# A change to a kernel

A Trainium2 kernel in raw Bass. Each change is traced through the code before it is run; then its result is given, and at the end why.

## The inputs

From the reference program:

~~~python
kernel_name = 'mk_decoder_preln_d2_seqx_r4_218c71'
~~~

The reference program's inputs, by name, type and shape:

~~~text
x: float32 [16, 256, 256]
ctx_1024: float32 [16, 256, 256]
fside_Bx1xSxS2_0: float32 [16, 1, 256, 256]
L0_attn_Wq: float32 [16, 256, 64]
L0_attn_Wk: float32 [16, 256, 64]
L0_attn_Wv: float32 [16, 256, 64]
L0_attn_Wo: float32 [16, 64, 256]
L0_attn_bq: float32 [16, 64]
L0_attn_bk: float32 [16, 64]
L0_attn_bv: float32 [16, 64]
L0_attn_bo: float32 [256]
L0_xattn_Wq: float32 [1024, 256]
L0_xattn_Wk: float32 [1024, 256]
L0_xattn_Wv: float32 [1024, 256]
L0_xattn_Wo: float32 [256, 1024]
L0_ffn_norm_weight: float32 [256]
L0_ffn_gate_w: float32 [8, 256]
L0_ffn_w1: float32 [8, 512, 256]
L0_ffn_b1: float32 [8, 512]
L0_ffn_w2: float32 [8, 256, 512]
L0_ffn_b2: float32 [8, 256]
L1_attn_w_qkv: float32 [768, 256]
L1_attn_w_out: float32 [256, 256]
L1_xattn_Wq: float32 [256, 256]
L1_xattn_bq: float32 [256]
L1_xattn_Wk: float32 [256, 256]
L1_xattn_bk: float32 [256]
L1_xattn_Wv: float32 [256, 256]
L1_xattn_bv: float32 [256]
L1_ffn_w_q: float32 [256, 512]
L1_ffn_w_k: float32 [256, 512]
L1_ffn_w_gate: float32 [256, 64]
L1_ffn_value_experts: float32 [8, 8, 256, 64]
L1_ffn_output_experts: float32 [8, 8, 64, 256]
~~~

## The kernel

This version passes the check below. Parts that the changes do not touch are left out, as marked.

~~~python
from contextlib import ExitStack
import concourse.bass as bass
from concourse import mybir
ALU = mybir.AluOpType
ACT = mybir.ActivationFunctionType
F32 = mybir.dt.float32
F32R = mybir.dt.float32r
X = mybir.AxisListType.X
P = 128
D = 256
DC = D // P
S = 256
# ... lines 13 to 35 left out
def lagged(b, s, d, steps):
    back = s - d
    at = back % steps
    over = (at - back) // steps
    if isinstance(b, int):
        n = b * steps + back
        if n < 0 or n >= B * steps:
            return None
        return n, at, b - over
    return b * steps + back, at, (b - over if over else b)
# ... lines 46 to 140 left out
def attention(nc, c, tag, pieces, w, load_next, cross=False, causal=False, bias=None, bo=None):
# ... lines 142 to 144 left out
    with ExitStack() as ctx:
# ... lines 146 to 223 left out
        def _(pe):
# ... lines 225 to 275 left out
            def turn(g, s):
                for j in range(2):
                    pe.wait_ge(normed, 2 * g + j + 1)
                    if late(g, 1):
                        pe.wait_ge(prT_ready, 2 * g + j - 1)
                    for i in range(ST):
                        for t in range(i + 1 if causal else ST):
                            last = nc.tensor.transpose(ps_t[j][:, t * S + i * P:t * S + (i + 1) * P],
                                                       pr[:, 2 * (s % 4) + j, i, t * P:(t + 1) * P], c.ident[:])
                    last.then_inc(turned, 1)
# ... lines 286 to 306 left out
            def slot(b, s):
# ... lines 308 to 313 left out
                if at := lagged(b, s, 3, PAIRS):
                    turn(at[0], at[1])
# ... lines 316 to 322 left out
        def _(dve):
# ... lines 324 to 357 left out
            def row_max(g, s, j):
                dve.wait_ge(scored, 2 * g + j + 1)
                if late(g, 1):
                    dve.wait_ge(exped, 2 * g + j - 1)
                dve.sem_inc(c.waited, 1)
                for i in range(ST):
                    n = (i + 1) * P if causal else S
                    add = c.causal[:, (ST - 1 - i) * P:(ST - 1 - i) * P + n] if causal else mask[:, i, :]
                    last = nc.vector.tensor_tensor_reduce(sm[:, j, i, 0:n], ps_s[j][:, i * S:i * S + n], add, -1.0,
                                                          3.0e38, ALU.add, ALU.min, nmx[:, j, i:i + 1])
                last.then_inc(maxed, 1)
# ... lines 369 to 413 left out
            def slot(b, s):
# ... lines 415 to 424 left out
                if at := lagged(b, s, 1, PAIRS):
                    if at[1] == 0 and cross:
                        take_mask(at[2])
                    row_max(at[0], at[1], 0)
                    row_max(at[0], at[1], 1)
# ... lines 430 to 529 left out
def experts(nc, c, tag, pieces, w1, w2, gate_w, b1, b2, norm_w, load_next):
    E, FC, LAST = 8, 4, 1
    with ExitStack() as ctx:
# ... lines 533 to 545 left out
        one = sb("one", [P, 2, ST, E])
# ... lines 547 to 668 left out
        def _(dve):
# ... lines 670 to 706 left out
            def best(b, r):
# ... lines 708 to 713 left out
                chosen(nc.vector.tensor_tensor(one[:, r], eq[:], pick[:].unsqueeze(2).broadcast_to([P, ST, E]),
                                               ALU.is_equal), b, k + 4)
            def strike_best(b):
                chosen(nc.vector.scalar_tensor_tensor(logits[:], one[:, 0], NEG_MIN, logits[:], ALU.mult, ALU.add), b, 6)
            def take_diff(b):
                chosen(nc.vector.tensor_tensor(diff[:], top[:, 1, :], top[:, 0, :], ALU.subtract), b, 12)
            def weigh(b):
# ... lines 721 to 729 left out
                for r in range(2):
                    nc.vector.tensor_tensor(part[:, r], one[:, r], wt[:, r, :].unsqueeze(2).broadcast_to([P, ST, E]),
# ... lines 732 to 768 left out
            def slot(b, s):
                now = lagged(b, s, 0, E)
# ... lines 771 to 774 left out
                if now:
                    split_h(now[0], s, (0, 1))
# ... lines 777 to 781 left out
                if now:
                    split_h(now[0], s, (2, 3))
# ... lines 784 to 839 left out
def small_heads(nc, c, tag, w_qk, w_v, load_next, softmax, bq=None, bk=None, bv=None, w_out=None):
    STEPS, J, HD, W = 4, 4, 16, 32
    V_LAG = 3 if softmax else 2
    B_LAG = V_LAG + 1
    LAST = B_LAG if softmax else B_LAG + 2
    SW = ST * S if softmax else 3 * P
    def step_heads(wide, s):
        return wide[:, (s // 2) * P:(s // 2 + 1) * P].rearrange("p (j t e) -> p j t e", j=J, t=2)[:, :, s % 2, :]
    with ExitStack() as ctx:
# ... lines 849 to 857 left out
        vp = sb("vp", [P, STEPS, ST, J, W])
        wT = sb("wT", [P, 2, J, SW])
        zT = sb("zT", [P, 2, S])
        den = sb("den", [P, ST, J])
        inv = sb("inv", [P, ST, J])
        if softmax:
            ctx_stage = sb("ctx_stage", [P, DC, S])
            ctxT = sb("ctxT", [P, DC, S])
            nmx = sb("nmx", [P, J, ST])
            pr = sb("pr", [P, J, ST, S])
            o = sb("o", [P, ST, J, HD])
# ... lines 869 to 874 left out
        ps_s = [ps(f"ps_s{j}") for j in range(J)]
# ... lines 876 to 910 left out
        def _(sp):
            if not softmax:
# ... lines 913 to 931 left out
        if not softmax:
# ... lines 933 to 953 left out
        def _(pe):
            c.wait_weights(pe, tag)
            src = ctxT if softmax else xnT
# ... lines 957 to 965 left out
            def project(g, s, b):
                if s == 0:
                    pe.wait_ge(xnT_ready, b + 1)
                    if softmax:
                        pe.wait_ge(ctx_ready, b + 1)
                if s == 1:
                    pe.wait_ge(qk_ready, 2 * b + 1)
                    for i in range(ST):
                        for dc in range(DC):
                            last = nc.tensor.matmul(ps_p[:, i * D:(i + 1) * D], src[:, dc, i * P:(i + 1) * P],
                                                    w_v[:, dc, :], start=(dc == 0), stop=(dc == DC - 1))
                    last.then_inc(v_ps, 1)
                if s == 2:
                    pe.wait_ge(v_taken, b + 1)
                if s % 2 == 0:
                    for w in range(2):
                        for dc in range(DC):
                            last = nc.tensor.matmul(ps_p[:, w * S:(w + 1) * S], w_qk[:, s // 2, w, dc, :],
                                                    (xnT if w == 0 else src)[:, dc, :], start=(dc == 0), stop=(dc == DC - 1))
                    last.then_inc(proj, 1)
            def scores(g, s):
                pe.wait_ge(split_ready, g + 1)
                if late(g, 1):
                    if softmax:
                        pe.wait_ge(exped, J * g)
                    else:
                        pe.wait_ge(w_even, 2 * g)
                        pe.wait_ge(w_odd, 2 * g)
                for i in range(ST):
                    for j in range(J):
                        rows = slice(32 * j, 32 * j + 32)
                        still = split[rows, s % 2, i * P:(i + 1) * P]
                        if softmax:
                            last = nc.tensor.matmul(ps_s[j][:, i * S:(i + 1) * S], still, qk[rows, s // 2, 1, :],
                                                    start=True, stop=True)
                        else:
                            last = nc.tensor.matmul(ps_s[j][:, i * S:(i + 1) * S - i * P], still,
                                                    qk[rows, s // 2, 0, i * P:S], start=True, stop=True)
                        if i == ST - 1:
                            last.then_inc(scored, 1)
            def turn(g, s, j):
                pe.wait_ge(exped, J * g + j + 1)
                if late(g, 1) or j >= 2:
                    pe.wait_ge((w_even, w_odd)[j % 2], 2 * g + j // 2)
                for i in range(ST):
                    for t in range(ST):
                        last = nc.tensor.transpose(ps_t[j % 2][:, t * S + i * P:t * S + (i + 1) * P],
                                                   pr[:, j, i, t * P:(t + 1) * P], c.ident[:])
                last.then_inc(turned, 1)
            def values(g, s):
                pe.wait_ge(v_ready, g + 1)
                pe.wait_ge(w_even, 2 * g + 2)
                pe.wait_ge(w_odd, 2 * g + 2)
                if late(g, 1):
                    pe.wait_ge(zT_ready, g)
                    pe.wait_ge(o_ready, g)
                for t in range(ST):
                    q0 = 0 if softmax else t * P
                    for j in range(J):
                        last = nc.tensor.matmul(ps_z[W * j:W * (j + 1), q0:S], vp[:, s, t, j, :],
                                                wT[:, s % 2, j, t * S:t * S + S - q0], start=(t == 0), stop=(t == ST - 1),
                                                tile_position=(0, W * j))
                last.then_inc(z_done, 1)
            def back(g, s):
                pe.wait_ge(zT_ready, g + 1)
                for i in range(ST):
                    last = nc.tensor.transpose(ps_z[:, S + i * P:S + (i + 1) * P], zT[:, s % 2, i * P:(i + 1) * P], c.ident[:])
                last.then_inc(backed, 1)
            def turn_o(b):
                pe.wait_ge(o_ready, STEPS * b + STEPS)
                if late(b, 1):
                    pe.wait_ge(added, b)
                for dc in range(DC):
                    for i in range(ST):
                        last = nc.tensor.transpose(ps_t[0][:, dc * S + i * P:dc * S + (i + 1) * P],
                                                   o_all[:, i, dc * P:(dc + 1) * P], c.ident[:])
                last.then_inc(oT_ps, 1)
            def output(b):
                pe.wait_ge(oT_ready, b + 1)
                for i in range(ST):
                    for dc in range(DC):
                        last = nc.tensor.matmul(ps_t[0][:, i * D:(i + 1) * D], oT[:, dc, i * P:(i + 1) * P],
                                                w_out[:, dc, :], start=(dc == 0), stop=(dc == DC - 1))
                last.then_inc(out_ps, 1)
            def slot(b, s):
                if s == STEPS - 1 and (not isinstance(b, int) or b + 1 < B):
# ... lines 1052 to 1068 stand in the diff
            turn_x(0)
            run_steps(pe, STEPS, slot, LAST)
        @block.vector
        def _(dve):
            nc.vector.memset(vp[:], 0.0).then_inc(filled, 1)
            dve.wait_ge(filled, 1)
            nc.vector.memset(vp[:, :, :, :, HD:HD + 1], 1.0).then_inc(filled, 1)
            dve.wait_ge(root, 1)
            nc.vector.reciprocal(rstd[:], rstd[:]).then_inc(root, 1)
            dve.wait_ge(root, 2)
            dve.wait_ge(filled, 2)
            if not softmax:
                dve.wait_ge(keep_made, 3)
            c.wait_weights(dve, tag)
            def normalise(b):
                if late(b, 1):
                    dve.wait_ge(xnT_ps, b)
                for i in range(ST):
                    n = b * ST + i
                    last = nc.vector.tensor_scalar(xn[:, i, :], c.x[:, bass.ds(n, 1), :].rearrange("p a d -> p (a d)"),
                                                   c.mv[:, bass.ds(n, 1), 0:1].rearrange("p a d -> p (a d)"),
                                                   rstd[:, bass.ds(n, 1)], ALU.subtract, ALU.mult)
                last.then_inc(xn_ready, 1)
            def low_part(g, s, b):
                n = 2 * b + s // 2
                dve.wait_ge(proj, n + 1)
                if late(g, 1):
                    dve.wait_ge(qk_ready, n)
                nc.vector.tensor_scalar(low[:], ps_p[:], 0.0, None, ALU.min).then_inc(phi_s, 1)
            def features(g, s, b):
                n = 2 * b + s // 2
                dve.wait_ge(phi_s, 2 * n + 2)
                if late(g, STEPS):
                    dve.wait_ge(scored, J * g - 2 * J)
                nc.vector.scalar_tensor_tensor(qk[:, s // 2].rearrange("p w s -> p (w s)"), ps_p[:], 0.0, low[:],
                                               ALU.max, ALU.add).then_inc(qk_ready, 1)
            def fill_v(g, s, b):
                dve.wait_ge(v_taken, b + 1)
                if late(g, STEPS):
                    dve.wait_ge(z_done, g - STEPS + 1)
                for i in range(ST):
                    got = step_heads(v_all[:, i, :], s)
                    if bv is not None:
                        last = nc.vector.tensor_tensor(vp[:, s, i, :, 0:HD], got, step_heads(bv[:], s), ALU.add)
                    else:
                        last = nc.vector.tensor_copy(vp[:, s, i, :, 0:HD], got)
                last.then_inc(v_ready, 1)
            def apart(g, s, b):
                dve.wait_ge(qk_ready, 2 * b + s // 2 + 1)
                if late(g, 2):
                    dve.wait_ge(scored, J * g - J)
                nc.vector.tensor_scalar(split[:, s % 2, :], qk[:, s // 2, 0, :], c.half16[:, s % 2:s % 2 + 1], None,
                                        ALU.mult).then_inc(split_ready, 1)
            def row_max(g, s, j):
                dve.wait_ge(scored, J * g + j + 1)
                if late(g, 1):
                    dve.wait_ge(exped, J * g + j - J + 1)
                nc.vector.tensor_reduce(nmx[:, j, :], ps_s[j][:].rearrange("p (i s) -> p i s", i=ST), X, ALU.max,
                                        negate=True).then_inc(maxed, 1)
            def take_odd(g, s, j):
                dve.wait_ge(turned, J * g + j + 1)
                if late(g, 2):
                    dve.wait_ge(z_done, g - 1)
                nc.vector.tensor_copy(wT[:, s % 2, j, :], ps_t[1][:]).then_inc(w_odd, 1)
            def keep_past(g, s, j):
                dve.wait_ge(scored, J * g + j + 1)
                if late(g, 2):
                    dve.wait_ge(z_done, g - 1)
                nc.vector.tensor_tensor(wT[:, s % 2, j, :], ps_s[j][:, 0:SW], keep[:], ALU.mult).then_inc((w_even, w_odd)[j % 2], 1)
            def finish(g, s, b):
                z = ps_z[:, S:2 * S].rearrange("p (i j w) -> p i j w", i=ST, j=J)
                dve.wait_ge(backed, g + 1)
                nc.vector.tensor_scalar(den[:], z[:, :, :, HD:HD + 1].rearrange("p i j w -> p i (j w)"), 1e-6, None,
                                        ALU.max).then_inc(den_s, 1)
                dve.wait_ge(den_s, 2 * g + 1)
                nc.vector.reciprocal(inv[:], den[:]).then_inc(den_s, 1)
                dve.wait_ge(den_s, 2 * g + 2)
                if softmax:
                    if late(g, 1):
                        dve.wait_ge(added, g)
                    dst = lambda i: o[:, i]
                else:
                    if s == 0 and late(g, STEPS):
                        dve.wait_ge(oT_ps, b)
                    dst = lambda i: step_heads(o_all[:, i, :], s)
                for i in range(ST):
                    last = nc.vector.tensor_tensor(dst(i), z[:, i, :, 0:HD],
                                                   inv[:, i, :].unsqueeze(2).broadcast_to([P, J, HD]), ALU.mult)
                last.then_inc(o_ready, 1)
                if softmax:
                    dve.wait_ge(o_ready, g + 1)
                    xs = c.x[:, bass.ds(b * ST, ST), (s // 2) * P:(s // 2 + 1) * P].rearrange(
                        "p i (j t e) -> p i j t e", j=J, t=2)[:, :, :, s % 2, :]
                    nc.vector.tensor_tensor(xs, xs, o[:], ALU.add).then_inc(added, 1)
            def add_output(b):
                dve.wait_ge(out_ps, b + 1)
                xb = c.x[:, bass.ds(b * ST, ST), :].rearrange("p a d -> p (a d)")
                nc.vector.tensor_tensor(xb, xb, ps_t[0][:], ALU.add).then_inc(added, 1)
            def new_stats(b):
                dve.wait_ge(added, STEPS * b + STEPS if softmax else b + 1)
# ... lines 1169 to 1195 stand in the diff
                    if s == 1:
                        add_output(b - 2)
                    if s == 3:
                        new_stats(b - 2)
                if s == 1 and (not isinstance(b, int) or b + 1 < B):
                    normalise(b + 1)
            normalise(0)
            run_steps(dve, STEPS, slot, LAST)
            if w_out is not None:
                add_output(B - 1)
                new_stats(B - 1)
        @block.scalar
        def _(act):
            nc.scalar.activation(rstd[:], c.mv[:, :, 1:2].rearrange("p a d -> p (a d)"), ACT.Sqrt,
                                 bias=c.eps[:]).then_inc(root, 1)
            c.wait_weights(act, tag)
            def take_xT(b):
                act.wait_ge(xnT_ps, b + 1)
                nc.scalar.copy(xnT[:].rearrange("p c s -> p (c s)"), ps_p[:]).then_inc(xnT_ready, 1)
            def take_qk(g, s, b):
                if s % 2:
                    return
                n = 2 * b + s // 2
                if softmax:
                    act.wait_ge(proj, n + 1)
                    if late(g, STEPS):
                        act.wait_ge(scored, J * g - 2 * J)
                    for w, bias in enumerate((bq, bk)):
                        last = nc.scalar.activation(qk[:, s // 2, w, :], ps_p[:, w * S:(w + 1) * S], ACT.Identity,
                                                    bias=bias[:, s // 2:s // 2 + 1])
                    last.then_inc(qk_ready, 1)
                else:
                    act.wait_ge(phi_s, 2 * n + 1)
                    nc.scalar.activation(low[:], low[:], ACT.Exp).then_inc(phi_s, 1)
            def apart(g, s, b):
                act.wait_ge(qk_ready, 2 * b + s // 2 + 1)
                if late(g, 2):
                    act.wait_ge(scored, J * g - J)
                nc.scalar.mul(split[:, s % 2, :], qk[:, s // 2, 1, :], c.half16k[:, s % 2:s % 2 + 1]).then_inc(split_ready, 1)
            def take_v(b):
                act.wait_ge(v_ps, b + 1)
                if late(b, 1):
                    act.wait_ge(v_ready, STEPS * b)
                nc.scalar.copy(v_all[:].rearrange("p i d -> p (i d)"), ps_p[:]).then_inc(v_taken, 1)
            def exponentials(g, s, j):
                act.wait_ge(maxed, J * g + j + 1)
                if late(g, 1):
                    act.wait_ge(turned, J * g + j - J + 1)
                for i in range(ST):
                    last = nc.scalar.activation(pr[:, j, i, :], ps_s[j][:, i * S:(i + 1) * S], ACT.Exp, bias=nmx[:, j, i:i + 1])
                last.then_inc(exped, 1)
            def take_even(g, s, j):
                act.wait_ge(turned, J * g + j + 1)
                if late(g, 2):
                    act.wait_ge(z_done, g - 1)
                nc.scalar.copy(wT[:, s % 2, j, :], ps_t[0][:]).then_inc(w_even, 1)
            def take_z(g, s):
                act.wait_ge(z_done, g + 1)
                if late(g, 2):
                    act.wait_ge(backed, g - 1)
                nc.scalar.copy(zT[:, s % 2, :], ps_z[:, 0:S]).then_inc(zT_ready, 1)
            def slot(b, s):
# ... lines 1258 to 1271 stand in the diff
                    take_z(at[0], at[1])
                if not softmax and now:
                    apart(*now)
                if w_out is not None and (at := lagged(b, s, B_LAG + 1, STEPS)) and at[1] == STEPS - 1:
                    act.wait_ge(oT_ps, at[2] + 1)
                    if late(at[2], 1):
                        act.wait_ge(out_ps, at[2])
                    nc.scalar.copy(oT[:].rearrange("p c s -> p (c s)"), ps_t[0][:]).then_inc(oT_ready, 1)
            take_xT(0)
            run_steps(act, STEPS, slot, LAST)
def gated_heads(nc, c, tag, pieces, w_qk, w_gate, w_val, w_out, load_own):
    STEPS, E, HEADS, LAST = 4, 8, 8, 5
    K = 4
    AHEAD = 3
    with ExitStack() as ctx:
        sb = lambda name, shape, dt=F32: ctx.enter_context(nc.sbuf_tensor(f"{tag}_{name}", shape, dt))
        ps = lambda name: ctx.enter_context(nc.psum_tensor(f"{tag}_{name}", [P, 512], F32))
        sem = lambda name: ctx.enter_context(nc.semaphore(f"{tag}_{name}"))
        rstd = sb("rstd", [P, TILES])
        xn = sb("xn", [P, ST, D])
        xnT = sb("xnT", [P, DC, S])
        xs = [sb(f"xs{n}", [P, DC, S], F32R) for n in range(2)]
        rev = sb("rev", [P, ST * HEADS, E])
        gate = sb("gate", [P, ST * HEADS, E])
        eq = sb("eq", [P, ST * HEADS, E])
        best = sb("best", [P, ST * HEADS])
        gm = sb("gm", [P, ST * HEADS, E])
        gm_step = sb("gm_step", [P, STEPS, ST, 2, E])
        gm_late = sb("gm_late", [P, STEPS, ST, 2, E])
        qT = sb("qT", [P, 2, 2, S])
        kT = sb("kT", [P, 2, S])
        gv = sb("gv", [P, 2, E, 64])
        v = sb("v", [P, STEPS, ST, P])
        keys = lambda i: slice(i * P, i * P + (i + 1) * P)
        sm = sb("sm", [P, 2, 3 * P])
        nmx = sb("nmx", [P, 2, ST])
        pr = sb("pr", [P, 4, 3 * P])
        sums = sb("sums", [P, 4, ST])
        inv = sb("inv", [P, 4, ST])
        prT = sb("prT", [P, 4, 3 * P])
        zT = sb("zT", [P, 2, S])
        z = sb("z", [P, ST, P])
        zg = sb("zg", [P, 2, E, 64])
        zgT = [sb(f"zgT{n}", [P, 2, 4, P], F32R) for n in range(2)]
        x_sum = sb("x_sum", [P, ST, D])
        ps_qk, ps_s, ps_t, ps_g, ps_z, ps_out = (ps(n) for n in ("ps_qk", "ps_s", "ps_t", "ps_g", "ps_z", "ps_out"))
        ps_v = [ps("ps_v0"), ps("ps_v1")]
        root = sem("root")
        xn_ready = sem("xn_ready")
        xnT_ps = sem("xnT_ps")
        xnT_ready = sem("xnT_ready")
        xs_round = sem("xs_round")
        xs_ready = sem("xs_ready")
        gate_ps = sem("gate_ps")
        gate_exp = sem("gate_exp")
        pick_s = sem("pick_s")
        piece = sem("piece")
        kept = sem("kept")
        proj = sem("proj")
        q_ready = sem("q_ready")
        v_ps = sem("v_ps")
        v_gated = sem("v_gated")
        v_ready = sem("v_ready")
        scored = sem("scored")
        maxed = sem("maxed")
        exped = sem("exped")
        inverted = sem("inverted")
        normed = sem("normed")
        turned = sem("turned")
        prT_ready = sem("prT_ready")
        z_done = sem("z_done")
        zT_ready = sem("zT_ready")
        backed = sem("backed")
        z_ready = sem("z_ready")
        zg_ready = sem("zg_ready")
        zg_ps = sem("zg_ps")
        zgT_round = sem("zgT_round")
        zgT_ready = sem("zgT_ready")
        out_ps = sem("out_ps")
        x_in = sem("x_in")
# ... lines 1352 to 1392 left out
        def _(pe):
# ... lines 1394 to 1440 left out
            def turn(g, s, j):
                pe.wait_ge(normed, 2 * g + j + 1)
                if late(g, 1) or j:
                    pe.wait_ge(prT_ready, 2 * g + j)
                for i in range(ST):
                    for t in range(i + 1):
                        last = nc.tensor.transpose(ps_t[:, t * S + i * P:t * S + (i + 1) * P],
                                                   pr[:, 2 * (s % 2) + j, (i + t) * P:(i + t + 1) * P], c.ident[:])
                last.then_inc(turned, 1)
# ... lines 1450 to 1460 left out
            def back(g, s):
                pe.wait_ge(zT_ready, g + 1)
                for i in range(ST):
                    last = nc.tensor.transpose(ps_z[:, S + i * P:S + (i + 1) * P], zT[:, s % 2, i * P:(i + 1) * P], c.ident[:])
                last.then_inc(backed, 1)
# ... lines 1466 to 1487 left out
            def slot(b, s):
                now, one, two = (lagged(b, s, d, STEPS) for d in range(3))
                five = lagged(b, s, 5, STEPS)
                if now:
                    if s == 0:
                        gates(b)
                    project(now[0], s)
                if at := lagged(b, s, 4, STEPS):
                    back(at[0], at[1])
                for k in range(K):
                    if now:
                        project_v(now[0], s, k, b)
                    if k % 2 == 0 and one:
                        scores(one[0], one[1], k // 2)
                    if k % 2 and two:
                        turn(two[0], two[1], k // 2)
                    if five:
                        turn_zg(five[0], five[1], k, b + 1 if now else B)
# ... lines 1506 to 1516 left out
        def _(dve):
# ... lines 1518 to 1574 left out
            def row_max(g, s, j):
                dve.wait_ge(scored, 2 * g + j + 1)
                if late(g, 1):
                    dve.wait_ge(exped, 2 * g + j - 1)
                dve.sem_inc(c.waited, 1)
                for i in range(ST):
                    n = (i + 1) * P
                    add = c.causal_min[:, (ST - 1 - i) * P:(ST - 1 - i) * P + n]
                    last = nc.vector.tensor_tensor_reduce(sm[:, j, keys(i)], ps_s[:, i * S:i * S + n], add, -1.0,
                                                          3.0e38, ALU.add, ALU.min, nmx[:, j, i:i + 1])
                last.then_inc(maxed, 1)
# ... lines 1586 to 1616 left out
            def slot(b, s):
                now, one, five = (lagged(b, s, d, STEPS) for d in (0, 1, 5))
# ... lines 1619 to 1621 left out
                if now and s == 0:
                    choose(b)
                for k in range(K):
# ... lines 1625 to 1628 left out
                    if now:
                        if k == 0:
                            cut_piece(now[0], s)
                        gate_v(now[0], s, k)
                    if one and k % 2 == 0:
                        row_max(one[0], one[1], k // 2)
                    if five:
                        rest_zgT(five[0], k)
                    if now:
                        sum_v(now[0], s, k)
                    if one and k % 2:
                        norm(one[0], one[1], k // 2)
# ... lines 1641 to 1656 left out
        def _(act):
# ... lines 1658 to 1705 left out
            def slot(b, s):
                now, one, two, five = (lagged(b, s, d, STEPS) for d in (0, 1, 2, 5))
                if now:
                    if s == 0:
                        take_gates(b)
                    take_qk(now[0], s)
                for k in range(K):
                    if two and k % 2:
                        take_prT(two[0], two[1], k // 2)
                    if five:
                        take_zgT(five[0], k)
                    if one and k % 2 == 0:
                        exponentials(one[0], one[1], k // 2)
# ... lines 1719 to 1767 left out
def program(nc, dram, mid, out):
# ... lines 1769 to 1773 left out
    with ExitStack() as ctx:
# ... lines 1775 to 1870 left out
        with ExitStack() as room:
# ... lines 1872 to 1874 left out
            small_heads(nc, c, "l1", l1_qk, l1_v, load_c1, softmax=False, w_out=l1_out)
            small_heads(nc, c, "c1", c1["qk"], c1["v"], load_val, softmax=True, bq=c1["bq"], bk=c1["bk"], bv=c1["bv"])
# ... lines 1877 to 1897 left out
~~~

## The check

Each version is built for the chip and then run in the instruction-level simulator with its race detector on. The run must end, and the outputs must be finite and agree with the reference within bounds. A version can fail by a data race, a semaphore race, a deadlock, NaN or inf, wrong values, a read of memory that it has not written, or a refusal by the build. The simulator fills memory that was never written with NaN and refuses most reads of bytes that still belong to an earlier tile.

## Change 1, to the kernel above

~~~diff
--- before.py
+++ after.py
@@ -1052,17 +1052,23 @@
                     turn_x(b + 1)
                 if at := lagged(b, s, 0, STEPS):
                     project(*at)
-                if at := lagged(b, s, B_LAG, STEPS):
+                if not softmax and (at := lagged(b, s, B_LAG, STEPS)):
                     back(at[0], at[1])
                 if w_out is not None and (at := lagged(b, s, B_LAG + 1, STEPS)) and at[1] == STEPS - 1:
                     turn_o(at[2])
+                two = lagged(b, s, 2, STEPS) if softmax else None
+                for j in range(J // 2):
+                    if two:
+                        turn(two[0], two[1], j)
                 if at := lagged(b, s, 1, STEPS):
                     scores(at[0], at[1])
-                for j in range(J):
-                    if softmax and (at := lagged(b, s, 2, STEPS)):
-                        turn(at[0], at[1], j)
+                for j in range(J // 2, J):
+                    if two:
+                        turn(two[0], two[1], j)
                 if at := lagged(b, s, V_LAG, STEPS):
                     values(at[0], at[1])
+                if softmax and (at := lagged(b, s, B_LAG, STEPS)):
+                    back(at[0], at[1])
                 if w_out is not None:
                     if (at := lagged(b, s, B_LAG + 2, STEPS)) and at[1] == STEPS - 1:
                         output(at[2])
@@ -1169,27 +1175,34 @@
                 batch_stats(nc, dve, c, stats, b)
             def slot(b, s):
                 now, one = lagged(b, s, 0, STEPS), lagged(b, s, 1, STEPS)
-                if one:
-                    fill_v(*one)
-                if not softmax and now and s % 2 == 0:
-                    low_part(*now)
+                two = lagged(b, s, 2, STEPS) if softmax else None
                 ended = lagged(b, s, B_LAG, STEPS)
-                if ended and not softmax:
-                    finish(*ended)
-                for j in range(J):
+                if softmax:
+                    if two:
+                        take_odd(two[0], two[1], 1)
+                    for j in range(J):
+                        if one:
+                            row_max(one[0], one[1], j)
+                    if two:
+                        take_odd(two[0], two[1], 3)
+                    if now:
+                        apart(*now)
+                    if ended:
+                        finish(*ended)
                     if one:
-                        if softmax:
-                            row_max(one[0], one[1], j)
-                        else:
+                        fill_v(*one)
+                else:
+                    if one:
+                        fill_v(*one)
+                    if now and s % 2 == 0:
+                        low_part(*now)
+                    if ended:
+                        finish(*ended)
+                    for j in range(J):
+                        if one:
                             keep_past(one[0], one[1], j)
-                    if ended and softmax and j == 0:
-                        finish(*ended)
-                    if not softmax and now and s % 2 == 0 and j == 0:
-                        features(*now)
-                    if softmax and j % 2 and (at := lagged(b, s, 2, STEPS)):
-                        take_odd(at[0], at[1], j)
-                if softmax and now:
-                    apart(*now)
+                        if now and s % 2 == 0 and j == 0:
+                            features(*now)
                 if ended and softmax and ended[1] == STEPS - 1:
                     new_stats(ended[2])
                 if w_out is not None and late(b, 2):
@@ -1258,14 +1271,16 @@
                 now, one, two = (lagged(b, s, d, STEPS) for d in range(3))
                 if s == STEPS - 1 and (not isinstance(b, int) or b + 1 < B):
                     take_xT(b + 1)
+                if softmax and two:
+                    take_even(two[0], two[1], 0)
                 if now:
                     take_qk(*now)
                     if s == 1:
                         take_v(b)
                 if softmax:
                     for j in range(J):
-                        if j % 2 == 0 and two:
-                            take_even(two[0], two[1], j)
+                        if j == 2 and two:
+                            take_even(two[0], two[1], 2)
                         if one:
                             exponentials(one[0], one[1], j)
                 if at := lagged(b, s, V_LAG, STEPS):
~~~

### Trace

1. Hunks in order.
 - PE `slot`: `back(four)` keeps its place for `not softmax` and moves to after `values` for softmax. The softmax turns are split: j=0,1 before `scores`, j=2,3 after. Touches `ps_z`, `ps_t[0..1]`, `ps_s[j]`, `backed`, `turned`, `scored`, `z_done`.
 - DVE `slot`: the softmax order becomes `take_odd(two,1)`, four `row_max(one,j)`, `take_odd(two,3)`, `apart(now)`, `finish(ended)`, `fill_v(one)`. The other branch is written out separately. Touches `wT`, `nmx`, `split`, `o`, `c.x`, `vp`, `w_odd`, `maxed`, `split_ready`, `o_ready`, `added`, `v_ready`.
 - ACT `slot`: `take_even(two,0)` moves before `take_qk`; `take_even(two,2)` stays at j == 2. Touches `wT`, `w_even`.

2. Lags. For softmax `V_LAG = 3`, `B_LAG = 4`, `LAST = 4`, `STEPS = 4`. `lagged` gives `n = b * steps + back`, so in global slot n: now = n, one = n-1, two = n-2, values run on n-3 and back/finish on n-4. The diff shows the three softmax slot bodies except the guard of PE's `turn_x(b + 1)` and the trailing lines of the DVE and ACT slots, which are printed.

3. Non-softmax branch ("l1", built first). PE: `two` is None, so both turn loops are empty; `back` stands before `turn_o`, `scores` and `values` as before. DVE: `fill_v`, `low_part`, `finish`, then `keep_past` j=0, `features`, `keep_past` j=1..3. Previously, within j=0, `keep_past` also came ahead of `features`. ACT: `take_even` is guarded by `softmax`. The order is therefore identical for this call, and nothing new arises.

4. Are the early turns in the softmax PE slot satisfiable? `turn(n-2, 0)` waits `exped >= 4(n-2)+1` and `w_even >= 2(n-2)`. The exponentials of n-2 are issued by ACT in slot n-1, and `take_even(n-3, 2)` also in slot n-1. `turn(n-2, 1)` waits `w_odd >= 2(n-2)`, from `take_odd(n-3, 3)` in DVE slot n-1. All lie one slot back.

5. `scores(n-1)` waits `split_ready >= n`, raised by `apart(n-1)` in DVE slot n-1, and `exped >= 4(n-1)`, the exponentials of n-2 in ACT slot n-1. `turn(n-2, 2)` waits `w_even >= 2(n-2)+1`, which is `take_even(n-2, 0)`. In ACT slot n only `take_xT` can precede it, and that needs `turn_x`, the PE's first act. `turn(n-2, 3)` waits `w_odd >= 2(n-2)+1`, which is `take_odd(n-2, 1)`, first in DVE slot n. No cycle up to here.

6. Are the moved copies ordered against their readers? `take_even` and `take_odd` keep `turned >= J*g+j+1` and, for `late(g, 2)`, `z_done >= g-1`, which guards the two-deep `wT[:, s % 2, ...]`. For g = n-2 the needed count is n-3, from `values(n-4)` in PE slot n-1. These waits travel with the functions, so the move leaves no unguarded write to `wT`.

7. `row_max(n-1, j)` waits `scored >= 4(n-1)+j+1` and `exped >= 4(n-1)+j-3`; the latter is `exponentials(n-2, j)`, a slot back. `exponentials(n-1, j)` waits `turned >= 4(n-1)+j-3`, which is `turn(n-2, j)`. For j=2 and 3 the PE reaches that turn after `scores(n-1)`, whose waits belong to slot n-1. No loop forms among these.

8. Now the moved `back`. Question: does anything that PE waits for before `back(n-4)` depend on `back(n-4)`? In `values`, for g = n-3:
 `if late(g, 1): pe.wait_ge(zT_ready, g); pe.wait_ge(o_ready, g)`.
 The first asks `zT_ready >= n-3`, the take of step n-4 by `take_z` in ACT slot n-1; fine. The second asks `o_ready >= n-3`, so finishes of steps 0 to n-4 must be complete.

9. Who raises `o_ready`? The printed increment is `last.then_inc(o_ready, 1)` in `finish`, once per step. `finish(n-4)` runs in DVE slot n and opens with `dve.wait_ge(backed, g + 1)`, that is `backed >= n-3`. `backed` rises in `back`, once per step, through `last.then_inc(backed, 1)`. The count n-3 comes from `back(n-4)`, which PE now issues in slot n after `values(n-3)`.

10. Real numbers. Slot 3: `values(0)`; `late(0, 1)` is evidently false for the first step, since nothing has been finished, and it issues; no `back` yet. ACT then does `take_z(0)`, so `zT_ready` = 1. Slot 4: PE does `project(4)` where a next batch exists, turns 0 and 1 of step 2, `scores(3)`, turns 2 and 3 of step 2, then `values(1)`, which waits `o_ready >= 1` with the value 0. DVE in slot 4 passes `take_odd(2,1)`, the row maxima of step 3, `take_odd(2,3)`, `apart(4)` if present, and stops in `finish(0)` at `backed >= 1` with the value 0. `back(0)` is PE's next call after `values(1)`. PE waits on DVE, DVE waits on PE.

11. Can the queues slip past? The `wait_ge` on PE is ahead of `back(0)` in PE's own program; the Trainium skill allows only LDWEIGHTS to be pulled ahead of running matmuls, and the transposes' `backed` increment comes on completion, so it cannot fire early. The body of `late` is left out; should it turn true only at a later g, the same equations hold for that g. A middle trip, slot 9, has `values(6)` wanting `o_ready >= 6`, needing `finish(5)`, needing `back(5)`, again later in slot 9. The drain slots repeat the order.

12. The former order closed this: `back(n-4)` stood ahead of `scores` and `values`, so `backed` reached n-3 before PE asked for `o_ready`. The wait itself guards real sharing: `values` writes `ps_z[.., q0:S]` while `finish` reads `ps_z[:, S:2 * S]`, the same bank.

13. Remaining place: `fill_v(n-1)` now follows `finish(n-4)`. It keeps `v_taken >= b+1` and `z_done >= g-3`, and `values(n-1)` reads it two slots later, so by itself it would be harmless. `vp`, `o` and `c.x` keep their waits too. No new operand or buffer appears, so space and operand rules are untouched.

14. Weighing: races and wrong data are not shown by any printed line. The cycle `values(1)` → `finish(0)` → `back(0)` → `values(1)` holds on every schedule in the softmax call "c1", at its slot 4. The forecast is that the run stops there in a deadlock.

Verdict before the run: it deadlocks (chance of passing: 2 in 100).

### Result

The version deadlocked.

~~~text
DeadlockException: Deadlock detected!
simulate(): machine quiescent with 41 timeline(s) still parked — deadlock:
  core 0 I-11313: parked on SemWait { wait: SyncWait { sync_type: semaphore, id: 252, ant_name: Some("c1_proj"), wait_mode: sem_ge_reg, wait_value: None, wait_reg: Some("Pool_tmp_11310") }, receive_overhead_ns: 8 }
  core 0 I-11513: parked on SemWait { wait: SyncWait { sync_type: semaphore, id: 153, ant_name: Some("c1_o_ready"), wait_mode: sem_ge_reg, wait_value: None, wait_reg: Some("PE_tmp_11503") }, receive_overhead_ns: 29 }
  core 0 I-12218: parked on SemWait { wait: SyncWait { sync_type: semaphore, id: 155, ant_name: Some("c1_backed"), wait_mode: sem_ge_reg, wait_value: None, wait_reg: Some("DVE_tmp_12167") }, receive_overhead_ns: 7 }
[cut]
~~~

## Trying a fix

Steps 8 to 10 found it: PE's I-11513 is parked on `c1_o_ready` in `values`, DVE's I-12218 on `c1_backed` in `finish`. The moved `back` must precede `values` again; placing it after turns 2 and 3 keeps the intended delay. The list of 41 is cut.

~~~diff
--- before.py
+++ after.py
@@ -1066,8 +1066,8 @@
                     if two:
                         turn(two[0], two[1], j)
+                if softmax and (at := lagged(b, s, B_LAG, STEPS)):
+                    back(at[0], at[1])
                 if at := lagged(b, s, V_LAG, STEPS):
                     values(at[0], at[1])
-                if softmax and (at := lagged(b, s, B_LAG, STEPS)):
-                    back(at[0], at[1])
                 if w_out is not None:
                     if (at := lagged(b, s, B_LAG + 2, STEPS)) and at[1] == STEPS - 1:
~~~

In slot n, `back(n-4)` waits only for `take_z(n-4)` of slot n-1, so `finish(n-4)` can raise `o_ready` before `values(n-3)` needs it. DVE reaches `finish` after `take_odd`, the row maxima and `apart`; their producers stand before `values` on PE or earlier on ACT. `fill_v` still precedes its reader by two slots. The remaining risk is a left-out wait in `turn_x` or the context path, which looks small. Chance of passing: 91 in 100.

The patched version passed the check.

The pass confirms that `back` ahead of `values` ends the deadlock in the simulator; the patched version was not run on a chip. The patch cures the fault and keeps the split turns and the new DVE and ACT orders. It gives up `values(n-3)` ahead of `back(n-4)`. `values` still waits for `finish(n-4)`, now behind the row maxima and `apart` on DVE; no other printed place needs mending.

## Why change 1 failed

The deciding rule comes from the code: a wait may not depend on an increment issued later on the same queue. Before the change, `back` stood ahead of `values` on PE, which protected these lines. A chip would hang too: the Trainium skill's hang guide lists unsatisfiable semaphore waits as a cause, and PE's reordering covers LDWEIGHTS only.

The trace in hindsight. The forecast was right, and steps 8 to 10 decided it; the recount agrees, as does slot 9 in step 11. Step 10 guesses at `late(0, 1)`, whose body is left out, but does not depend on it: with g = 0 the wait would ask for `o_ready >= 0`, which holds at once. What it needs is that `late(1, 1)` is true, and steps 2, 10 and 11 lean on the unseen `run_steps`. The results settle that the cycle closes in the call "c1" and that the patched version no longer has it. They do not settle the slot: the wait values sit in registers and are not printed.

To carry over. When a call moves later on one engine's queue, list what its semaphore increment releases on other engines, and check that no wait now ahead of the call on its own queue needs that release.
